# A change to a kernel

A Trainium2 kernel in raw Bass. Each change is traced through the code before it is run; then its result is given, and at the end why.

## The inputs

From the reference program:

~~~python
kernel_name = 'mk_seq_preln_d4_jaxref_r8_4e0b3b'
~~~

The reference program's inputs, by name, type and shape:

~~~text
L0_attn_x: float32 [16, 512, 128]
L0_attn_qkv_w: float32 [128, 384]
L0_attn_qkv_b: float32 [384]
L0_attn_out_w: float32 [128, 128]
L0_attn_out_b: float32 [128]
L0_attn_norm1_w: float32 [128]
L0_attn_norm2_w: float32 [128]
L0_attn_mlp_w1: float32 [128, 512]
L0_attn_mlp_b1: float32 [512]
L0_attn_mlp_w2: float32 [512, 128]
L0_attn_mlp_b2: float32 [128]
L0_ffn_W_r: float32 [128, 128]
L0_ffn_W_k: float32 [128, 128]
L0_ffn_W_v: float32 [128, 128]
L0_ffn_mu_r: float32 [128]
L0_ffn_mu_k: float32 [128]
L1_attn_Wq: float32 [128, 16, 64]
L1_attn_Wkv_down: float32 [128, 32]
L1_attn_Wk_up: float32 [32, 16, 64]
L1_attn_Wv_up: float32 [32, 16, 64]
L1_attn_Wout: float32 [16, 64, 128]
L1_ffn_router_w0: float32 [128, 32]
L1_ffn_wg0: float32 [32, 128, 64]
L1_ffn_wu0: float32 [32, 128, 64]
L1_ffn_wd0: float32 [32, 64, 128]
L1_ffn_router_w1: float32 [128, 32]
L1_ffn_wg1: float32 [32, 128, 64]
L1_ffn_wu1: float32 [32, 128, 64]
L1_ffn_wd1: float32 [32, 64, 128]
L2_attn_Wq: float32 [128, 128]
L2_attn_bq: float32 [128]
L2_attn_Wk: float32 [128, 128]
L2_attn_bk: float32 [128]
L2_attn_Wv: float32 [128, 128]
L2_attn_bv: float32 [128]
L2_attn_Wo: float32 [128, 128]
L2_attn_bo: float32 [128]
L2_ffn_router_w: float32 [8, 128]
L2_ffn_expert_weights: float32 [8, 128, 128]
L3_attn_norm_w: float32 [128]
L3_attn_in_proj_w: float32 [772, 128]
L3_attn_conv_w: float32 [512, 4]
L3_attn_conv_b: float32 [512]
L3_attn_dt_bias: float32 [4]
L3_attn_A_log: float32 [4]
L3_attn_D_param: float32 [4]
L3_attn_gate_w: float32 [256]
L3_attn_out_proj_w: float32 [128, 256]
L3_ffn_gamma1: float32 [128]
L3_ffn_Wq: float32 [128, 128]
L3_ffn_bq: float32 [128]
L3_ffn_Wdown: float32 [128, 64]
L3_ffn_bdown: float32 [64]
L3_ffn_Wup: float32 [64, 256]
L3_ffn_bup: float32 [256]
L3_ffn_Wo: float32 [128, 128]
L3_ffn_bo: float32 [128]
L3_ffn_gamma2: float32 [128]
L3_ffn_Wg: float32 [128, 8]
L3_ffn_bg: float32 [8]
L3_ffn_We: float32 [8, 128, 128]
~~~

## The kernel

This version passes the check below. Parts that the changes do not touch are left out, as marked.

~~~python
from contextlib import ExitStack
import numpy as np
import concourse.bass as bass
from concourse import mybir
ALU = mybir.AluOpType
ACT = mybir.ActivationFunctionType
AX = mybir.AxisListType.X
F32 = mybir.dt.float32
BF16 = mybir.dt.bfloat16
U32 = mybir.dt.uint32
SEQS, T, D = 16, 512, 128
TAPS = 4
PAD = TAPS - 1
P = 128
NT = T // P
PAIR = (0, 1)
H = 16
DH = D // H
# ... lines 19 to 21 left out
NE1, HID = 32, 64
NE2 = 8
# ... lines 24 to 28 left out
def program(nc, dram, x_in, out, scratch):
    with ExitStack() as ctx:
        def sb(name, shape, dt=F32):
            return ctx.enter_context(nc.sbuf_tensor(name, shape, dt))
# ... lines 33 to 35 left out
        W = {name: sb("w_" + name, list(dram[name].shape), dram[name].dtype)[:] for name in resident}
# ... lines 37 to 42 left out
        X = pair_sb("x", [P, NT, D])
# ... lines 44 to 54 left out
        NMAX = [sb(f"nmax{i}", [P, HG]) for i in range(4)]
# ... lines 56 to 64 left out
        bank = [ctx.enter_context(nc.psum_tensor(f"bank{i}", [P, 512], F32)) for i in range(8)]
        def pb(q, b):
            return bank[4 * q + b][:]
        def pb3(q, b, n=4):
            return bank[4 * q + b][:].rearrange("p (t d) -> p t d", t=n)
        at = 0
# ... lines 71 to 75 left out
        class Signals(dict):
            def __missing__(self, name):
                if len(self) == len(pool_of_signals):
                    pool_of_signals.append(ctx.enter_context(nc.semaphore(f"signal{len(self)}")))
# ... lines 80 to 148 left out
        mo_lg = [cut(q, 0, 8, NE1) for q in PAIR]
        mo_ex = [cut(q, 256, 8, NE1) for q in PAIR]
        mo_m8 = [cut(q, 512, 8, 8) for q in PAIR]
        mo_i8 = [cut(q, 576, 8, 8) for q in PAIR]
        mo_if = [cut(q, 640, 8, 8) for q in PAIR]
        mo_w = [cut(q, 704, 4, 8) for q in PAIR]
        mo_c = [cut(q, 736, 8, NE1) for q in PAIR]
        mo_t = [cut(q, 992, 8, NE1) for q in PAIR]
        mo_c3 = [cut(q, 1248, 8 * 48) for q in PAIR]
        mo_ct = [cut(q, 1632, 512) for q in PAIR]
# ... lines 159 to 178 left out
        ident, ident_b = W["ident"], W["ident_b"]
        sg = Signals()
# ... lines 181 to 184 left out
        with nc.Fori(0, SEQS // 2) as pair:
            for first, last in PARTS:
                sg = Signals()
                with nc.Block(no_gpsimd_drain=True) as block:
                    @block.sync
                    def _(sp):
                        for q in PAIR if first == 0 else ():
                            src = x_in[bass.ds(pair, 1), q].rearrange("b (t p) d -> p (b t) d", p=P)
                            sp.dma_start(X[q][:], src).then_inc(sg[f"x_loaded{q}"], 16)
# ... lines 194 to 218 left out
                        for q in PAIR if last == LAYERS else ():
                            dst = out[bass.ds(pair, 1), q].rearrange("b (t p) d -> p (b t) d", p=P)
                            sp.wait_ge(sg["layers_done"], q + 1)
                            sp.dma_start(dst, X[q][:]).then_inc(sg["x_stored"], 16)
# ... lines 223 to 245 left out
                                    pool.memset(at_stack[m // 2][row:row + 32], 0.0).then_inc(sg["l2_pads"], 1)
                                    pool.wait_ge(sg["l2_pads"], m + 1)
                    @block.vector
# ... lines 249 to 255 stand in the diff
                            dve.wait_ge(sg["dve_order"], chain[0])
                        def rstd():
                            norm[0] += 1
                            dve.wait_ge(sg["rstd_ready"], norm[0])
                        def layernorm_stats(q):
                            for t in range(NT):
                                i = dve.bn_stats(BS[q][:, t], X[q][:, t])
# ... lines 263 to 266 left out
                        def layernorm_apply(q, ready):
                            rstd()
                            for t in range(NT):
                                i = dve.tensor_scalar(A[q][:, t], X[q][:, t], MV[q][:, t, 0:1], RS[q][:, t:t + 1],
# ... lines 271 to 283 left out
                        def attention(tag):
                            def divide(c):
# ... lines 286 to 288 left out
                                dve.tensor_tensor(at_y[q][j], bank[6][:], F[q][:, PAD:],
                                                  ALU.mult).then_inc(sg[tag + "_y"], 1)
                            to_divide = None
                            for unit, block, used, ended in STEPS:
                                if unit is not None:
# ... lines 294 to 297 left out
                                    s = bank[k % 3][:, 0:P * (i + 1) * len(heads)]
# ... lines 299 to 301 left out
                                if block is not None and not on_act(block[0]):
# ... lines 303 to 306 left out
                                    dve.tensor_copy(PT[b % 3][:].rearrange("p t d -> p (t d)"),
                                                    bank[3 + b % 3][:]).then_inc(sg[tag + "_probt_dve"], 1)
                                if block is not None and block[1:] == (0, 0):
# ... lines 310 to 313 left out
                                    dve.reciprocal(at_rec, at_sum[:, c % 2]).then_inc(sg[tag + "_rec"], 1)
# ... lines 315 to 318 left out
                        def l0_attention():
# ... lines 320 to 327 left out
                            for q in PAIR:
                                dve.memset(l0_st[q][:, :, :, H * (DH + 1):], 0.0)
                                for half in range(2):
                                    dve.wait_ge(sg["l0_kv_mm"], 2 * q + half + 1)
                                    kv = pb3(q, 2 + half, 2)
                                    bias = W["l0_bkv"].unsqueeze(1)
# ... lines 334 to 349 left out
                            for q in PAIR:
                                for c in range(NT - 1):
                                    dve.wait_ge(sg["l0_state_mm"], (NT - 1) * q + c + 1)
                                    s_ps = pb(q, c)[:, 0:2 * H * (DH + 1)].rearrange("p (s c) -> p s c", s=2)
                                    bd = W["l0_diag"].unsqueeze(1).broadcast_to([P, 2, H * (DH + 1)])
# ... lines 355 to 361 left out
                            def divide(c):
                                q, j = divmod(c, HG)
                                dve.wait_ge(sg["l0_norm_mm"], c + 1)
                                dve.tensor_scalar(l0_rec, bank[7][:], 1e-6, None, ALU.add).then_inc(sg["l0_norm"], 1)
                                dve.wait_ge(sg["l0_norm"], c + 1)
                                done(dve.reciprocal(l0_rec, l0_rec))
                                dve.tensor_tensor(l0_y[q][j], l0_y[q][j], l0_rec, ALU.mult).then_inc(sg["l0_ctx"], 1)
                                dve.wait_ge(sg["l0_ctx"], c + 1)
                            for n in range(NT * QUARTETS):
# ... lines 371 to 373 left out
                                dve.tensor_tensor(PT[n % 3][:], bank[n % 3][:].rearrange("p (g t) -> p g t", g=HG),
                                                  W["l0_mask"].unsqueeze(1).broadcast_to([P, HG, P]),
# ... lines 376 to 379 left out
                            for q in PAIR:
                                done(dve.tensor_tensor(HR[q][:], A[q][:],
                                                       W["l0_bo"].unsqueeze(1).broadcast_to([P, NT, D]), ALU.add))
# ... lines 383 to 385 left out
                            for q in PAIR:
                                rms_apply(q, HR[q], B[q], "l0_b2")
                                done(dve.tensor_tensor(X[q][:], X[q][:], HR[q][:], ALU.add))
                                done(dve.tensor_tensor(X[q][:], X[q][:],
                                                       W["l0_b2"].unsqueeze(1).broadcast_to([P, NT, D]), ALU.add))
                            for q in PAIR:
                                dve.wait_ge(sg["l0_mlp_mm"], q + 1)
                                done(dve.tensor_tensor(X[q][:], X[q][:], pb3(q, 1), ALU.add))
                                layernorm_stats(q)
                        def l0_channel_mix():
# ... lines 396 to 408 left out
                            for q in PAIR:
# ... lines 410 to 412 left out
                                done(dve.scalar_tensor_tensor(X[q][:], B[q][:], 0.5, X[q][:], ALU.mult, ALU.add))
                                layernorm_stats(q)
                        def l1_attention():
# ... lines 416 to 423 left out
                            attention("l1")
                            for q in PAIR:
# ... lines 426 to 447 stand in the diff
                            return idx, w
                        def onehots(q, c, tmp, idx, w0, w1, n_e, g):
                            iota = W["iota"][:, 0:n_e].unsqueeze(1).broadcast_to([P, g, n_e])
                            dve.tensor_tensor(c, iota, idx[:, 0:g, 0:1].broadcast_to([P, g, n_e]), ALU.is_equal)
                            done(dve.tensor_tensor(tmp, iota, idx[:, 0:g, 1:2].broadcast_to([P, g, n_e]), ALU.is_equal))
                            dve.tensor_tensor(c, c, w0.unsqueeze(2).broadcast_to([P, g, n_e]), ALU.mult)
                            done(dve.tensor_tensor(tmp, tmp, w1.unsqueeze(2).broadcast_to([P, g, n_e]), ALU.mult))
                            done(dve.tensor_tensor(c, c, tmp, ALU.add))
                        def thirds(c, c3, ready):
                            done(dve.tensor_copy(c3[:, :, 0], c))
                            done(dve.tensor_tensor(c, c, c3[:, :, 0], ALU.subtract))
                            done(dve.tensor_copy(c3[:, :, 1], c))
                            done(dve.tensor_tensor(c, c, c3[:, :, 1], ALU.subtract))
                            dve.tensor_copy(c3[:, :, 2], c).then_inc(sg[ready], 1)
# ... lines 462 to 477 stand in the diff
                                    dve.wait_ge(sg["m_silu"], k + 1)
                                    dve.wait_ge(sg["m_up"], k + 1)
                                    done(dve.tensor_tensor(mo_h[k % 3], mo_silu[k % 3], bank[2 + k % 2][:], ALU.mult))
                                    dve.wait_ge(sg["m_b"], k + 1)
                                    dve.tensor_tensor(mo_h[k % 3], mo_h[k % 3], bank[4 + k % 2][:],
                                                      ALU.mult).then_inc(sg["m_h"], 1)
                            for q in PAIR:
                                dve.wait_ge(sg["m_back_mm"], q + 1)
                                done(dve.tensor_tensor(X[q][:], X[q][:], pb3(q, 0), ALU.add))
                        def l2_attention():
# ... lines 488 to 491 left out
                            for q in PAIR:
                                for s, (bias, table) in enumerate((("l2_bk", "l2_rope_k"), ("l2_bq", "l2_rope_q"))):
                                    dve.wait_ge(sg["l2_qk_mm"], 2 * q + s + 1)
                                    done(dve.scalar_tensor_tensor(at_kq[q][s], pb(q, s), W[bias], W[table],
                                                                  ALU.add, ALU.mult))
                                    thirds(at_kq[q][s].unsqueeze(1), at_parts[q][:, s].unsqueeze(1), "l2_parts")
                                dve.wait_ge(sg["l2_v_mm"], q + 1)
                                dve.memset(at_va[q][:, :, D:], 0.0)
                                dve.tensor_tensor(at_va[q][:, :, 0:D], pb3(q, 2), W["l2_bv"].unsqueeze(1).broadcast_to(
                                    [P, NT, D]), ALU.add).then_inc(sg["l2_v"], 1)
                            attention("l2")
                            for q in PAIR:
                                done(dve.tensor_tensor(X[q][:], X[q][:],
                                                       W["l2_bo"].unsqueeze(1).broadcast_to([P, NT, D]), ALU.add))
                                dve.wait_ge(sg["l2_out_mm"], q + 1)
                                done(dve.tensor_tensor(X[q][:], X[q][:], pb3(q, 1), ALU.add))
                                layernorm_stats(q)
                        def gated_input(q, e, k, tag, used):
                            dve.wait_ge(sg[tag + "_weights"], k + 1)
                            if e >= 2:
                                dve.wait_ge(sg[tag + "_up"], used)
                            dve.tensor_tensor(mo_fb[q][:, e % 2], F[q][:, PAD:], pb(q, 1 + e % 2),
                                              ALU.mult).then_inc(sg[tag + "_fb"], 1)
# ... lines 515 to 549 stand in the diff
                                rms_stats(q, A[q][:], B[q][:])
                            for q in PAIR:
                                rms_apply(q, A[q], B[q], "l3_b")
                            for q in PAIR:
# ... lines 554 to 556 left out
                                done(dve.tensor_tensor(dtr, pb(q, 3)[:, 0:NT * NH3].rearrange("p (t h) -> p t h", t=NT),
                                                       W["l3_dtb"].unsqueeze(1).broadcast_to([P, NT, NH3]), ALU.add))
                                done(dve.tensor_scalar(neg, dtr, -1.0, None, ALU.mult))
                                dve.tensor_tensor(neg, neg, dtr, ALU.min).then_inc(sg["l3_absdt"], 1)
                            for q in PAIR:
# ... lines 562 to 565 left out
                                dve.tensor_tensor(da, dt, neg_a[:].unsqueeze(1).broadcast_to([P, NT, NH3]),
# ... lines 567 to 577 left out
                                for t in range(NT):
                                    xh = ma_xt[q][:, t].rearrange("p (h c) -> p h c", h=NH3)
                                    dve.tensor_tensor(ma_y[q][:, t], ma_xt[q][:, t], W["l3_d"], ALU.mult)
                                    dve.tensor_tensor(ma_xd[q][:, t].rearrange("p (h c) -> p h c", h=NH3), xh,
                                                      sm[:, 2, 4 * t:4 * t + 4].unsqueeze(2).broadcast_to([P, NH3, HP3]),
# ... lines 583 to 585 left out
                                for t in range(NT):
                                    i = dve.tensor_tensor(ma_xt[q][:, t].rearrange("p (h c) -> p h c", h=NH3),
                                                          ma_xd[q][:, t].rearrange("p (h c) -> p h c", h=NH3),
                                                          sm[:, 9, 4 * t:4 * t + 4].unsqueeze(2).broadcast_to([P, NH3, HP3]),
# ... lines 590 to 592 left out
                            for t in range(NT):
                                for q in PAIR:
# ... lines 595 to 597 left out
                                    dve.tensor_tensor(PT[q][:], PR[q][:].rearrange("p (h t) -> p h t", h=NH3),
                                                      pb(q, 1)[:, 0:P].unsqueeze(1).broadcast_to([P, NH3, P]),
                                                      ALU.mult).then_inc(sg["l3_w"], 1)
                                    if t > 0:
                                        ec = sm[:, 7, 4 * t:4 * t + 4].unsqueeze(2).broadcast_to([P, NH3, HP3])
# ... lines 603 to 610 left out
                                    if t < NT - 1:
# ... lines 612 to 616 left out
                                        else:
                                            et = sm[:, 8, 4 * t:4 * t + 4].unsqueeze(2).broadcast_to([P, NH3, HP3])
# ... lines 619 to 633 left out
                        def l3_ffn():
# ... lines 635 to 672 left out
                            def gate(q):
                                lg = mo_lg[q][:, 0:NT, 0:NE2]
# ... lines 675 to 681 left out
                            def gate_weights(q):
                                lg = mo_lg[q][:, 0:NT, 0:NE2]
# ... lines 684 to 703 left out
                            def experts(q, numbers):
                                for e in numbers:
                                    gated_input(q, e, NE2 * q + e, "f", NE2 * q + e - 1)
# ... lines 707 to 714 left out
                            for q in PAIR:
                                if q == 1:
                                    experts(1, range(NE2))
                                dve.wait_ge(sg["f_up"], NE2 * (q + 1))
                                dve.tensor_tensor(X[q][:], X[q][:], pb3(q, 3), ALU.add).then_inc(sg["layers_done"], 1)
# ... lines 720 to 723 left out
                    def _(act):
                        top = [0]
                        def to_f(q, wait, n, ready, scale=1.0, b=0):
                            act.wait_ge(sg[wait], n)
                            act.activation(F[q][:, PAD:], pb(q, b), ACT.Copy, scale=scale).then_inc(sg[ready], 1)
                        def attention(tag):
                            for unit, block, used, ended in STEPS:
                                if unit is not None:
# ... lines 732 to 739 left out
                                    for u, g in enumerate(heads):
                                        e = act.activation(at_pr[k % len(at_pr)][:, u * w:(u + 1) * w],
                                                           bank[k % 3][:, u * w:(u + 1) * w], ACT.Exp,
                                                           bias=NMAX[k % 4][:, u:u + 1],
                                                           accum_out=at_sum[:, c % 2, HG * i + g:HG * i + g + 1])
                                    e.then_inc(sg[tag + "_exp"], 1)
                                if block is not None and on_act(block[0]):
# ... lines 747 to 750 left out
                                    act.activation(PT[b % 3][:].rearrange("p t d -> p (t d)"), bank[3 + b % 3][:],
                                                   ACT.Copy).then_inc(sg[tag + "_probt_act"], 1)
                                if ended is not None:
# ... lines 754 to 756 left out
                                    act.activation(F[ended // HG][:, PAD:], bank[7][:], ACT.Copy
                                                   ).then_inc(sg[tag + "_rec_rows"], 1)
                        def top2_exp(q, ex, w):
                            top[0] += 1
                            act.wait_ge(sg["top_shift"], top[0])
                            act.activation(ex, ex, ACT.Exp)
                            act.activation(w, w, ACT.Exp).then_inc(sg["top_exp"], 1)
                        def l0_attention():
                            for q in PAIR:
                                to_f(q, "l0_turn", q + 1, "l0_f", W["l0_n1"][:, 0:1])
                            for q in PAIR:
                                act.wait_ge(sg["l0_k_mm"], q + 1)
                                act.activation(l0_k[q], pb(q, 0), ACT.Relu, bias=W["l0_bk"][:, 0:1]
                                               ).then_inc(sg["l0_k"], 1)
                                act.wait_ge(sg["l0_q_mm"], q + 1)
                                act.activation(l0_q[q], pb(q, 1), ACT.Relu, bias=W["l0_bq"][:, 0:1]
                                               ).then_inc(sg["l0_q"], 1)
                            for c in range(QUARTETS + 2):
                                if c >= 2:
                                    act.wait_ge(sg["l0_av"], NT * (c - 1))
                                    act.activation(l0_y[(c - 2) // HG][(c - 2) % HG], bank[5 + c % 2][:], ACT.Copy
                                                   ).then_inc(sg["l0_y"], 1)
                                if c < QUARTETS:
                                    q, j = divmod(c, HG)
                                    act.wait_ge(sg["l0_k"], q + 1)
                                    for g in range(HG):
                                        h = HG * g + j
                                        act.activation(l0_km[c % 2][g], l0_k[q], ACT.Copy,
# ... lines 785 to 787 left out
                            for q in PAIR:
                                for m in range(4):
                                    act.wait_ge(sg["l0_up_mm"], 4 * q + m + 1)
                                    act.activation(l0_gelu[q][:, m], pb(q, 2 + m % 2), ACT.Gelu_apprx_tanh,
                                                   bias=W["l0_b1"][:, m:m + 1]).then_inc(sg["l0_gelu"], 1)
# ... lines 793 to 801 left out
                        def l1_attention():
                            for q in PAIR:
                                to_f(q, "l1_turn", q + 1, "l1_f")
                            for q in PAIR:
                                for g in range(HG):
                                    act.wait_ge(sg["l1_q_mm"], q * HG + g + 1)
                                    act.activation(at_q[q][:, g], pb(q, g % 2), ACT.Copy,
                                                   scale=HD1 ** -0.5).then_inc(sg["l1_q"], 1)
                            attention("l1")
# ... lines 811 to 823 stand in the diff
                                    act.wait_ge(sg["m_gate"], k + 1)
# ... lines 825 to 830 stand in the diff
                        def l2_attention():
                            for q in PAIR:
                                to_f(q, "l2_turn", q + 1, "l2_f", b=3)
                            attention("l2")
                        def small_ct(q, tag):
                            act.wait_ge(sg[tag + "_ct_mm"], q + 1)
                            act.activation(mo_ct[q].bitcast(BF16)[0:24, 0:T], pb(q, 2).bitcast(BF16)[0:24, 0:T],
                                           ACT.Copy).then_inc(sg[tag + "_ct"], 1)
                        def l2_moe():
                            for q in PAIR:
# ... lines 841 to 847 stand in the diff
                                to_f(q, "l3_turn_b", q + 1, "l3_f", W["l3_nw"][:, 0:1])
                            for q in PAIR:
                                act.wait_ge(sg["l3_absdt"], q + 1)
                                act.activation(ma_sm[q][:, 10], ma_sm[q][:, 1], ACT.Exp).then_inc(sg["l3_expdt"], 1)
                            for q in PAIR:
                                act.wait_ge(sg["l3_expdt"], q + 1)
                                act.activation(ma_sm[q][:, 1], ma_sm[q][:, 10], ACT.Ln, bias=1.0).then_inc(sg["l3_ln"], 1)
                            for q in PAIR:
                                for c in range(4):
                                    act.wait_ge(sg["l3_xb_mm"], 4 * q + c + 1)
                                    act.activation(ma_xc[q][:, c], pb(q, c % 2), ACT.Silu,
                                                   bias=W["l3_cb"][:, c:c + 1]).then_inc(sg["l3_xc"], 1)
# ... lines 860 to 876 left out
                            for q in PAIR:
                                for c in range(2):
                                    act.wait_ge(sg["l3_yt_mm"], 2 * q + c + 1)
                                    act.activation(ma_xc[q][:, c], pb(q, c), ACT.Copy,
                                                   scale=W["l3_gw"][:, c:c + 1]).then_inc(sg["l3_yt"], 1)
                        def l3_ffn():
                            for q in PAIR:
                                to_f(q, "f_turn", q + 1, "f_f", W["l3f_g1"][:, 0:1])
                            for q in PAIR:
                                act.wait_ge(sg["f_down_mm"], q + 1)
                                act.activation(ht_dt[q][0:64], pb(q, 0)[0:64], ACT.Identity,
                                               bias=W["l3f_bd"][0:64, 0:1]).then_inc(sg["f_dt"], 1)
# ... lines 889 to 891 left out
                            for q in PAIR:
# ... lines 893 to 895 left out
                                act.activation(mo_lg[q][:, 0:NT, 0:NE2], mo_lg[q][:, 0:NT, 0:NE2],
# ... lines 897 to 902 left out
                    def _(pe):
# ... lines 904 to 908 left out
                        def tokens_by(q, b, w, width, at=0, k=P, last=True):
# ... lines 910 to 919 left out
                        def attention(tag, scores, values):
                            for unit, block, used, ended in STEPS:
# ... lines 922 to 935 left out
                                if block is not None:
# ... lines 937 to 941 left out
                                    for g in range(HG):
                                        k, u = unit_of(c, i, g)
                                        at = P * (u * (i + 1) + m)
# ... lines 945 to 971 left out
                        def l0_attention():
# ... lines 973 to 999 left out
                            for n in range(units + 3):
# ... lines 1001 to 1011 left out
                                if 2 <= n < units + 2:
# ... lines 1013 to 1020 left out
                                    for s in range(2 if c else 0):
                                        for g in range(HG):
                                            at = (DH + 1) * (HG * g + j)
                                            pe.matmul(out_of[g], l0_st[q][:, c - 1, s, at:at + 32], l0_qcs[q][:, s, tok],
                                                      start=False, stop=False, skip_group_check=True)
                                    for g in range(HG):
                                        at = (DH + 1) * (H * c + HG * g + j)
# ... lines 1028 to 1106 left out
                        def l1_moe():
                            for q in PAIR:
                                turn(q, A[q], "m_a", q + 1, "m_turn")
# ... lines 1110 to 1126 stand in the diff
                                            pe.wait_ge(sg["m_silu"], k - 1)
                                        pe.matmul(bank[k % 2][:], W["mo_wg"][:, n * P:(n + 1) * P], F[q][:, PAD:], start=True,
                                                  stop=True).then_inc(sg["m_gate"], 1)
                                        if k >= 2:
                                            pe.wait_ge(sg["m_h"], k - 1)
                                        pe.matmul(bank[2 + k % 2][:], W["mo_wu"][:, n * P:(n + 1) * P], F[q][:, PAD:],
                                                  start=True, stop=True).then_inc(sg["m_up"], 1)
                                        g, p = n // (NE1 // 2), n % (NE1 // 2)
                                        pe.matmul(bank[4 + k % 2][:], W["sel32"][:, p * P:(p + 1) * P],
                                                  mo_ct[q].bitcast(BF16)[0:96, g * T:(g + 1) * T], start=True,
                                                  stop=True).then_inc(sg["m_b"], 1)
                                    if n >= 2:
                                        k = q * NE1 + n - 2
                                        pe.wait_ge(sg["m_h"], k + 1)
                                        pe.matmul(bank[6 + q][:], W["mo_wd"][:, (n - 2) * P:(n - 1) * P], mo_h[k % 3],
                                                  start=(n == 2), stop=(n == NE1 + 1),
# ... lines 1143 to 1148 left out
                        def l2_attention():
# ... lines 1150 to 1167 left out
                            for q in PAIR:
                                pe.wait_ge(sg["l2_y"], 2 * HG)
                                for t in range(NT):
                                    for j in range(HG):
                                        i = pe.matmul(pb3(q, 1)[:, t], at_y[q][j][:, t * P:(t + 1) * P],
# ... lines 1173 to 1187 stand in the diff
                                                  stop=(e == NE2), skip_group_check=True)
                                i.then_inc(sg[tag + "_up"], 1)
                        def small_turn(q, tag):
                            pe.wait_ge(sg[tag + "_c3"], q + 1)
                            c3 = mo_c3[q][:, 0:NT * 12].bitcast(BF16).rearrange("p (g e) -> p g e", e=24)
                            for t in range(NT):
                                i = pe.transpose(pb(q, 2).bitcast(BF16)[0:24, t * P:(t + 1) * P], c3[:, t], ident_b)
                            i.then_inc(sg[tag + "_ct_mm"], 1)
                        def l2_moe():
                            for q in PAIR:
                                turn(q, A[q], "n_a", q + 1, "n_turn")
                            for q in PAIR:
                                pe.wait_ge(sg["n_f"], q + 1)
# ... lines 1201 to 1211 stand in the diff
                            for q in PAIR:
                                pe.wait_ge(sg["l3_f"], q + 1)
                                tokens_by(q, 3, W["l3_win"][:, 768:772], NH3).then_inc(sg["l3_dt_mm"], 1)
# ... lines 1215 to 1244 left out
                            for t in range(NT):
                                tok = slice(t * P, (t + 1) * P)
                                for q in PAIR:
# ... lines 1248 to 1256 left out
                                    pe.matmul(pb(q, 0), W["neg_tri"],
                                              sm[:, 3, NH3 * t:NH3 * (t + 1)].unsqueeze(2).broadcast_to([P, NH3, P]),
                                              start=False, stop=False, skip_group_check=True)
                                    pe.matmul(pb(q, 0), ident_b, W["mask_tb"].unsqueeze(1).broadcast_to([P, NH3, P]),
# ... lines 1261 to 1300 left out
                        def l3_ffn():
# ... lines 1302 to 1319 left out
                            def gate(q):
                                turn(q, B[q], "f_b2", q + 1, "f_turn3")
                                pe.wait_ge(sg["f_f3"], q + 1)
# ... lines 1323 to 1329 stand in the diff
                            output(1)
                            pe.wait_ge(sg["f_ct"], 1)
                            experts(0, (0, 1, 2))
                            gate(1)
                            experts(0, (3, 4, 5))
                            small_turn(1, "f")
                            experts(0, (6, 7, 8))
                            pe.wait_ge(sg["f_ct"], 2)
                            experts(1, range(NE2 + 1))
# ... lines 1339 to 1341 left out
                numbers = sorted(s.num for s in pool_of_signals)
                assert numbers == list(range(numbers[0], numbers[-1] + 1)), numbers
                nc.vector.sem_clear(range(numbers[0], numbers[-1] + 1))
# ... lines 1345 to 1350 left out
def unit_of(c, i, g):
    n, heads = next((n, heads) for n, (tile, heads) in enumerate(UNITS) if tile == i and g in heads)
    return len(UNITS) * c + n, heads.index(g)
def last_block(k):
    c, n = divmod(k, len(UNITS))
    return len(BLOCKS) * c + BLOCKS.index((UNITS[n][0], UNITS[n][0]))
# ... lines 1357 to 1367 left out
    ended = [u[0] // len(BLOCKS) if u and u[1:] == BLOCKS[-1] else None for u in used]
    return list(zip(made + [None] * AV_LAG, turned + [None] * AV_LAG, used, ended))
AV_LAG = 2
# ... lines 1371 to 1376 stand in the diff
def tables():
    f4 = np.float32
# ... lines 1379 to 1381 left out
    c = {"ident": np.eye(P, dtype=f4), "ident_b": np.eye(P).astype(bf)}
# ... lines 1383 to 1397 left out
    c["iota"] = np.broadcast_to(np.arange(NE1), (P, NE1)).astype(f4)
# ... lines 1399 to 1405 left out
    sel32 = np.zeros((3, NE1, NE1 // 2, P))
    for p in range(NE1 // 2):
# ... lines 1408 to 1410 left out
    sel8 = np.zeros((3, NE2, NE2, P))
    for e in range(NE2):
# ... lines 1413 to 1415 left out
def kernel(**inputs):
# ... lines 1417 to 1446 left out
    for s in "gu":
        a["mo_w" + s] = np.concatenate([g[f"L1_ffn_w{s}{i}"].transpose(1, 0, 2).reshape(D, -1) for i in range(2)], 1)
# ... lines 1449 to 1483 left out
~~~

## The check

Each version is built for the chip and then run in the instruction-level simulator with its race detector on. The run must end, and the outputs must be finite and agree with the reference within bounds. A version can fail by a data race, a semaphore race, a deadlock, NaN or inf, wrong values, a read of memory that it has not written, or a refusal by the build. The simulator fills memory that was never written with NaN and refuses most reads of bytes that still belong to an earlier tile. The race detector takes semaphore waits and drains, with what follows from them, as order. Queue order serves between TensorE's matmuls and transposes, except in the row-tile case below; on another engine it does not order a compute instruction's write after an earlier compute instruction's read, whatever the distance. It also counts as data races, when nothing orders them, two engines on one PSUM bank and 32-partition quadrant, reads included; two matmuls from different row tiles of one tiling mode into one bank and quadrant; and two Pool instructions in which different Q7 cores both read or both write the same 16 partitions, the cores being counted from each operand's start partition. A wait on an engine's compute instruction covers its earlier compute instructions. Most reads of SBUF or PSUM bytes last written under another tensor's name are refused, padding included.

## Change 1, to the kernel above

~~~diff
--- before.py
+++ after.py
@@ -249,7 +249,7 @@
                     def _(dve):
                         chain = [0]
                         norm = [0]
-                        counts = {}
+                        tops = [0]
                         def done(ins):
                             chain[0] += 1
                             ins.then_inc(sg["dve_order"], 1)
@@ -426,22 +426,23 @@
                                 dve.wait_ge(sg["l1_out_mm"], q + 1)
                                 done(dve.tensor_tensor(X[q][:], X[q][:], pb3(q, 2), ALU.add))
                                 layernorm_stats(q)
-                        def top2(q, lg, n_e, groups, renorm):
-                            m8, i8, idx, w = mo_m8[q], mo_i8[q].bitcast(U32), mo_if[q], mo_w[q]
+                        def top2(q, lg, groups):
+                            m8, i8 = mo_m8[q], mo_i8[q].bitcast(U32)
                             for r in range(groups):
                                 i = dve.max(m8[:, r], lg[:, r])
                             done(i)
                             for r in range(groups):
                                 i = dve.max_index(i8[:, r], m8[:, r], lg[:, r])
                             done(i)
-                            g = groups
+                        def top2_weights(q, lg, n_e, g):
+                            m8, i8, idx, w = mo_m8[q], mo_i8[q].bitcast(U32), mo_if[q], mo_w[q]
                             ex = mo_ex[q][:, 0:g, 0:n_e]
                             dve.tensor_tensor(ex, lg, m8[:, 0:g, 0:1].broadcast_to([P, g, n_e]), ALU.subtract)
                             dve.tensor_tensor(w[:, 3, 0:g], m8[:, 0:g, 1], m8[:, 0:g, 0],
                                               ALU.subtract).then_inc(sg["top_shift"], 1)
                             done(dve.tensor_copy(idx[:, 0:g], i8[:, 0:g]))
-                            counts["top"] = counts.get("top", 0) + 1
-                            dve.wait_ge(sg["top_exp"], counts["top"])
+                            tops[0] += 1
+                            dve.wait_ge(sg["top_exp"], tops[0])
                             done(dve.tensor_reduce(w[:, 0, 0:g], ex, AX, ALU.add))
                             done(dve.reciprocal(w[:, 0, 0:g], w[:, 0, 0:g]))
                             done(dve.tensor_tensor(w[:, 1, 0:g], w[:, 0, 0:g], w[:, 3, 0:g], ALU.mult))
@@ -462,16 +463,24 @@
                         def l1_moe():
                             for q in PAIR:
                                 layernorm_apply(q, "m_a")
-                            for q in PAIR:
+                            def find(q):
                                 dve.wait_ge(sg["m_logits_mm"], q + 1)
                                 done(dve.tensor_copy(mo_lg[q], pb(q, 1)[:, 0:8 * NE1].rearrange("p (g e) -> p g e", g=8)))
-                                idx, w = top2(q, mo_lg[q], NE1, 8, False)
+                                top2(q, mo_lg[q], 8)
+                            def weigh(q):
+                                idx, w = top2_weights(q, mo_lg[q], NE1, 8)
                                 done(dve.tensor_scalar(w[:, 0:2], w[:, 0:2], 0.5, None, ALU.mult))
-                                onehots(q, mo_c[q], mo_t[q], idx, w[:, 0], w[:, 1], NE1, 8)
+                            def place(q):
+                                onehots(q, mo_c[q], mo_t[q], mo_if[q], mo_w[q][:, 0], mo_w[q][:, 1], NE1, 8)
                                 thirds(mo_c[q], mo_c3[q].bitcast(BF16).rearrange("p (g s e) -> p g s e", s=3, e=NE1),
                                        "m_c3")
+                            find(0)
+                            weigh(0)
+                            place(0)
                             for q in PAIR:
                                 for n in range(NE1):
+                                    if q == 0 and n in MOE_ROUTING:
+                                        (find, weigh, place)[MOE_ROUTING.index(n)](1)
                                     k = q * NE1 + n
                                     if k >= 3:
                                         dve.wait_ge(sg["m_down"], k - 2)
@@ -515,35 +524,51 @@
                         def l2_moe():
                             for q in PAIR:
                                 layernorm_apply(q, "n_a")
-                            for q in PAIR:
+                            def find(q):
                                 lg = mo_lg[q][:, 0:NT, 0:NE2]
                                 dve.wait_ge(sg["n_logits_mm"], q + 1)
                                 done(dve.tensor_copy(lg, pb(q, 1)[:, 0:NT * NE2].rearrange("p (t e) -> p t e", t=NT)))
-                                idx, w = top2(q, lg, NE2, NT, True)
-                                p0, p1, t2 = w[:, 0, 0:NT], w[:, 1, 0:NT], w[:, 2, 0:NT]
-                                t3 = w[:, 3, 0:NT]
-                                done(dve.tensor_tensor(t2, p0, p1, ALU.add))
-                                done(dve.tensor_scalar(t2, t2, 1e-6, None, ALU.add))
-                                done(dve.reciprocal(t2, t2))
-                                w0, w1 = w[:, 0, 4:8], w[:, 1, 4:8]
-                                dve.tensor_tensor(w0, p0, t2, ALU.mult)
-                                done(dve.tensor_tensor(w1, p1, t2, ALU.mult))
+                                top2(q, lg, NT)
+                            def weigh(q):
+                                idx, w = top2_weights(q, mo_lg[q][:, 0:NT, 0:NE2], NE2, NT)
+                                p0, p1, total, bias = (w[:, r, 0:NT] for r in range(4))
+                                w0, w1 = w[:, 0, NT:2 * NT], w[:, 1, NT:2 * NT]
+                                done(dve.tensor_tensor(total, p0, p1, ALU.add))
+                                done(dve.tensor_scalar(total, total, 1e-6, None, ALU.add))
+                                done(dve.reciprocal(total, total))
+                                dve.tensor_tensor(w0, p0, total, ALU.mult)
+                                done(dve.tensor_tensor(w1, p1, total, ALU.mult))
                                 dve.tensor_tensor(p0, p0, w0, ALU.mult)
                                 done(dve.tensor_tensor(p1, p1, w1, ALU.mult))
-                                done(dve.tensor_tensor(t3, p0, p1, ALU.add))
-                                done(dve.tensor_tensor(X[q][:], X[q][:], t3.unsqueeze(2).broadcast_to([P, NT, D]),
+                                done(dve.tensor_tensor(bias, p0, p1, ALU.add))
+                                done(dve.tensor_tensor(X[q][:], X[q][:], bias.unsqueeze(2).broadcast_to([P, NT, D]),
                                                        ALU.add))
-                                c = mo_c[q][:, 0:NT, 0:NE2]
-                                onehots(q, c, mo_t[q][:, 0:NT, 0:NE2], idx, w0, w1, NE2, NT)
+                            def place(q):
+                                c, w = mo_c[q][:, 0:NT, 0:NE2], mo_w[q]
+                                onehots(q, c, mo_t[q][:, 0:NT, 0:NE2], mo_if[q], w[:, 0, NT:2 * NT],
+                                        w[:, 1, NT:2 * NT], NE2, NT)
                                 thirds(c, mo_c3[q][:, 0:NT * 12].bitcast(BF16).rearrange("p (g s e) -> p g s e", s=3, e=NE2),
                                        "n_c3")
-                            for e in range(NE2):
-                                for q in PAIR:
-                                    gated_input(q, e, 2 * e + q, "n", 2 * (e - 2) + q + 1)
-                            for q in PAIR:
-                                dve.wait_ge(sg["n_up"], 2 * NE2 - 1 + q)
+                            def experts(q, numbers):
+                                for e in numbers:
+                                    gated_input(q, e, NE2 * q + e, "n", NE2 * q + e - 1)
+                            def add(q):
+                                dve.wait_ge(sg["n_up"], NE2 * (q + 1))
                                 done(dve.tensor_tensor(X[q][:], X[q][:], pb3(q, 3), ALU.add))
                                 layernorm_stats(q)
+                            find(0)
+                            weigh(0)
+                            place(0)
+                            find(1)
+                            experts(0, (0, 1))
+                            weigh(1)
+                            experts(0, (2, 3, 4))
+                            place(1)
+                            experts(0, (5, 6, 7))
+                            experts(1, (0, 1))
+                            add(0)
+                            experts(1, range(2, NE2))
+                            add(1)
                         def l3_mamba():
                             for q in PAIR:
                                 layernorm_apply(q, None)
@@ -811,13 +836,12 @@
                         def l1_moe():
                             for q in PAIR:
                                 to_f(q, "m_turn", q + 1, "m_f")
-                            for q in PAIR:
-                                top2_exp(q, mo_ex[q], mo_w[q][:, 3])
-                            for q in PAIR:
-                                for g in range(2):
-                                    act.wait_ge(sg["m_ct_mm"], 2 * q + g + 1)
-                                    act.activation(mo_ct[q].bitcast(BF16)[0:96, g * T:(g + 1) * T],
-                                                   pb(q, 2 + g).bitcast(BF16)[0:96, 0:T], ACT.Copy).then_inc(sg["m_ct"], 1)
+                            def combine_weights(q):
+                                act.wait_ge(sg["m_ct_mm"], q + 1)
+                                act.activation(mo_ct[q].bitcast(BF16)[0:96, :], bank[7][:].bitcast(BF16)[0:96, :],
+                                               ACT.Copy).then_inc(sg["m_ct"], 1)
+                            top2_exp(0, mo_ex[0], mo_w[0][:, 3])
+                            combine_weights(0)
                             for q in PAIR:
                                 for n in range(NE1):
                                     k = q * NE1 + n
@@ -825,6 +849,10 @@
                                     if k >= 3:
                                         act.wait_ge(sg["m_h"], k - 2)
                                     act.activation(mo_silu[k % 3], bank[k % 2][:], ACT.Silu).then_inc(sg["m_silu"], 1)
+                                    if k == MOE_ROUTING[1] - 1:
+                                        top2_exp(1, mo_ex[1], mo_w[1][:, 3])
+                                    if k == MOE_TURN:
+                                        combine_weights(1)
                             for q in PAIR:
                                 act.wait_ge(sg["m_down"], NE1 * (q + 1))
                                 act.activation(mo_acc[q], bank[6 + q][:], ACT.Copy).then_inc(sg["m_acc"], 1)
@@ -841,7 +869,6 @@
                                 to_f(q, "n_turn", q + 1, "n_f")
                             for q in PAIR:
                                 top2_exp(q, mo_ex[q][:, 0:NT, 0:NE2], mo_w[q][:, 3, 0:NT])
-                            for q in PAIR:
                                 small_ct(q, "n")
                         def l3_mamba():
                             for q in PAIR:
@@ -1110,17 +1137,20 @@
                             for q in PAIR:
                                 pe.wait_ge(sg["m_f"], q + 1)
                                 tokens_by(q, 1, W["mo_router"], 2 * NE1).then_inc(sg["m_logits_mm"], 1)
-                            for q in PAIR:
+                            def turn_weights(q):
                                 pe.wait_ge(sg["m_c3"], q + 1)
                                 c3 = mo_c3[q].bitcast(BF16).rearrange("p (g e) -> p g e", e=96)
                                 for g in range(2):
                                     for t in range(NT):
-                                        i = pe.transpose(pb(q, 2 + g).bitcast(BF16)[0:96, t * P:(t + 1) * P],
-                                                         c3[:, 2 * t + g], ident_b)
-                                    i.then_inc(sg["m_ct_mm"], 1)
-                            pe.wait_ge(sg["m_ct"], 4)
-                            for q in PAIR:
+                                        at = g * T + t * P
+                                        i = pe.transpose(bank[7][:].bitcast(BF16)[0:96, at:at + P], c3[:, 2 * t + g], ident_b)
+                                i.then_inc(sg["m_ct_mm"], 1)
+                            turn_weights(0)
+                            for q in PAIR:
+                                pe.wait_ge(sg["m_ct"], q + 1)
                                 for n in range(NE1 + 2):
+                                    if q == 0 and n == MOE_TURN:
+                                        turn_weights(1)
                                     if n < NE1:
                                         k = q * NE1 + n
                                         if k >= 2:
@@ -1173,15 +1203,15 @@
                                                       W["l2_wo4"][:, j], start=(j == 0), stop=(j == HG - 1),
                                                       skip_group_check=True)
                                 i.then_inc(sg["l2_out_mm"], 1)
-                        def expert_step(q, e, count, tag, weights):
+                        def expert_step(q, e, tag, weights):
                             if e < NE2:
                                 if e >= 2:
-                                    pe.wait_ge(sg[tag + "_fb"], count(e - 2))
+                                    pe.wait_ge(sg[tag + "_fb"], NE2 * q + e - 1)
                                 pe.matmul(pb(q, 1 + e % 2), W["sel8"][:, e * P:(e + 1) * P],
                                           mo_ct[q].bitcast(BF16)[0:24, 0:T], start=True,
                                           stop=True).then_inc(sg[tag + "_weights"], 1)
                             if e >= 1:
-                                pe.wait_ge(sg[tag + "_fb"], count(e - 1))
+                                pe.wait_ge(sg[tag + "_fb"], NE2 * q + e)
                                 for t in range(NT):
                                     i = pe.matmul(pb3(q, 3)[:, t], mo_fb[q][:, (e - 1) % 2, t * P:(t + 1) * P],
                                                   weights[:, (e - 1) * P:e * P], start=(e == 1 and t == 0),
@@ -1201,11 +1231,9 @@
                                 tokens_by(q, 1, W["l2f_router"], NE2).then_inc(sg["n_logits_mm"], 1)
                             for q in PAIR:
                                 small_turn(q, "n")
-                            for q in PAIR:
                                 pe.wait_ge(sg["n_ct"], q + 1)
-                            for e in range(NE2 + 1):
-                                for q in PAIR:
-                                    expert_step(q, e, lambda m: 2 * m + q + 1, "n", W["l2f_we"])
+                                for e in range(NE2 + 1):
+                                    expert_step(q, e, "n", W["l2f_we"])
                         def l3_mamba():
                             for q in PAIR:
                                 turn(q, B[q], "l3_b", q + 1, "l3_turn_b")
@@ -1323,7 +1351,7 @@
                                 tokens_by(q, 1, W["l3f_wg"], NE2).then_inc(sg["f_gate_mm"], 1)
                             def experts(q, steps):
                                 for e in steps:
-                                    expert_step(q, e, lambda m: NE2 * q + m + 1, "f", W["l3f_we"])
+                                    expert_step(q, e, "f", W["l3f_we"])
                             output(0)
                             gate(0)
                             small_turn(0, "f")
@@ -1371,6 +1399,8 @@
 STEPS = steps()
 PRODUCTS = (3, 2, 1)
 STACK_LOADS = sum(PRODUCTS) + len(PRODUCTS)
+MOE_ROUTING = (3, 6, 9)
+MOE_TURN = 14
 SETUP_ONLY = ("l3_cw", "l1_wq_t", "l1_wk_t", "l1_wv_t", "l1_wout")
 def on_act(b):
     return b % 10 in (2, 5, 8)
~~~

### Trace

1. The hunks in order.
   - DVE setup: `counts` becomes `tops = [0]`.
   - `top2` is split into `top2` (max, max_index into `mo_m8`, `mo_i8`) and `top2_weights` (`mo_ex`, `mo_w`, `mo_if`, `top_shift`, `top_exp`).
   - DVE `l1_moe`: `find`, `weigh` and `place` for q=0 run first. For q=1 they run inside the expert loop at n = 3, 6, 9. Touches `pb(q, 1)`, `mo_lg`, `mo_c3`, `m_c3`.
   - DVE `l2_moe`: the same split, with experts ordered q by q; touches `n_fb`, `n_up`.
   - ACT `l1_moe`: `combine_weights` copies all columns of `bank[7]`, partitions 0 to 95, to `mo_ct[q]`; q=1 work follows silu k=5 and k=14.
   - ACT `l2_moe`: the two loops merge.
   - PE `l1_moe`: `turn_weights` transposes into `bank[7]`; q=1 at n=14; `m_ct` counts 2 instead of 4.
   - PE `expert_step` and `l2_moe`: counts become `NE2 * q + e`.
   - Constants `MOE_ROUTING = (3, 6, 9)` and `MOE_TURN = 14`.

2. `tops`. Each DVE block starts `tops` at 0, and `sg = Signals()` is fresh for each part. `top2_weights` raises `top_shift`, then waits `top_exp` at 1, 2, .... ACT's `top[0]` counts the same way. For L1 both sides run q=0 then q=1. The counts agree.

3. Intermediate values kept between split calls. `find(1)` leaves `mo_m8[1]`, `mo_i8[1]` and `mo_lg[1]`; `weigh(1)` reads these. `place(1)` reads `mo_if[1]` and `mo_w[1]`. All are cut by q, and `weigh(0)` names only q=0 cuts. Each chained result ends in `done`, whose helper waits `dve_order`. `max` and `max_index` are issued in groups with `done` on the last, and a wait on a compute instruction covers the engine's earlier compute instructions. Nothing is lost between the calls in SBUF.

4. Does the new L1 placement deadlock? DVE reaches `weigh(1)` before iteration 6, having raised `m_h` to 6. ACT's silu k=5 needs `m_h` ≥ 3 and `m_gate` ≥ 6, then `top2_exp(1)` waits `top_shift` ≥ 2, which `weigh(1)` raises before waiting `top_exp` ≥ 2. `place(1)` runs before DVE iteration 9. PE at n=14 waits `m_c3` ≥ 2; what DVE needs before it is m_b of k ≤ 8, already issued. ACT's `combine_weights(1)` follows silu k=14, whose `m_gate` ≥ 15 is issued by PE just after `turn_weights(1)`. No cycle appears.

5. `bank[7]` as transpose target. Eight transposes at `g * T + t * P` reach bf16 column 1024, which is 2 KiB, exactly one bank, in even contiguous runs. q=0's are read by ACT, and PE waits `m_ct` ≥ 1 before the loop, hence before `turn_weights(1)` overwrites the bank. For q=0 the down products use `bank[6]`. For q=1 they use `bank[7]`, starting after `m_ct` ≥ 2. `mo_ct[1]` is likewise read only after that wait. This bank is covered.

6. Where do q=1's logits stay until `find(1)`? PE issues `tokens_by(q, 1, W["mo_router"], 2 * NE1)` and `find` reads `pb(q, 1)[:, 0:8 * NE1]`. With `return bank[4 * q + b][:]`, `pb(1, 1)` is bank 5. The expert loop writes `pe.matmul(bank[4 + k % 2][:], W["sel32"]...`, all 128 partitions and 512 columns, with `start=True`. For odd k that is bank 5. The question is whether PE waits for `find(1)` before k=1.

   PE by hand, q=0:
   - n=0, k=0: banks 0, 2, 4, with no wait after `m_ct` ≥ 1.
   - n=1, k=1: banks 1, 3, 5, also with no wait, since both guards require k ≥ 2.
   - n=2, k=2: `m_silu` ≥ 1, `m_h` ≥ 1, banks 0, 2, 4; then the down step for k=0.
   - n=3, k=3: `m_silu` ≥ 2, `m_h` ≥ 2, banks 1, 3, 5.

   `m_ct` ≥ 1 follows `place(0)` only; `find(1)` has not been issued by then. The former code waited `m_ct` ≥ 4, which followed both copies of the logits; that cover is gone.

7. DVE by hand. Iteration n=1 waits `m_b` ≥ 2 and multiplies by bank 5, so the logits are already overwritten before DVE comes to n=3. Iteration n=2 uses bank 4. At n=3, `find(1)` waits `m_logits_mm` ≥ 2, met long before, and copies bank 5 columns 0 to 255. Those columns hold k=1's broadcast weights or k=3's. The logits are lost on every schedule.

8. Is that read also unordered? PE's k=3 write into bank 5 waits only on `m_h` ≥ 2, raised at the end of DVE's iteration n=1, and `m_silu` ≥ 2 from ACT. Neither follows `find(1)`, which comes after iteration n=2. In the other direction, `find(1)` comes after DVE waits up to `m_b` ≥ 3 (k=2); `m_b` ≥ 4, which would announce k=3's write, is waited only after `find(1)`. So a VectorE read and a TensorE write of bank 5, on the same quadrants and columns, have no order between them. The Trainium skill's PSUM page states that two engines on one bank and quadrant at once raise a collision, with no arbitration by the chip. No semaphore closes this.

9. Correction check on k=5: it waits `m_h` ≥ 4, which follows iteration n=3 and so `find(1)`. Only k=3 is unordered with the read; k=1 is ordered, but before the read, which is the wrong side.

10. `l2_moe`. q=0's experts use `pb(0, 1)`, `pb(0, 2)` and `pb(0, 3)`, banks 1 to 3, while q=1's logits lie in bank 5; DVE runs `find(1)` before any expert. PE's q=1 step e=0 writes bank 5 after `n_ct` ≥ 2, which follows `place(1)`. `small_turn(1)` uses bank 6, and ACT reads it before e=1 overwrites it.
    `gated_input` for e waits `n_up` ≥ 8q+e-1, the product of expert e-2, matching the two `mo_fb` slots. PE's `n_fb` waits 8q+e-1 and 8q+e name experts e-2 and e-1. ACT's merged order is `top2_exp(0)`, `small_ct(0)`, `top2_exp(1)`, `small_ct(1)`, and DVE's `place(0)` precedes `weigh(1)`. This part closes.

11. The L3 gate lines that may call helpers are left out, and nothing is charged to them. Two faults stem from bank 5: an unordered read against PE's k=3 write, present on every schedule, and overwritten logits giving wrong routing for q=1. The race detector meets the first while running; wrong values would be seen only when outputs are compared. The forecast is a data race between DVE's `find(1)` copy and the `sel32` matmul of k=3.

Verdict before the run: it fails with a data race (chance of passing: 3 in 100).

### Result

The version failed with a data race.

~~~text
PsumBankConflict: PSUM bank conflict (core 0): DVE READ(bank5) and the earlier PE WRITE(bank5) both use PSUM bank 5, partitions 0-31, and nothing orders them: the earlier instruction is PE instruction #1705 and engine DVE is only synchronized with PE instructions through #1701.
Prior Instruction I-4658 :  PE Matmult out=[dt.float32@bank5_set:[[512, 128], [1, 512]]] in=[dt.bfloat16@arena0_set+3264:[[14336, 96], [1, 512]], dt.bfloat16@w_sel32_set+384:[[2048, 96], [1, 128]]] start_tensor_calc=True stop_tensor_calc=True tile_size=(128, 128) tile_position=(0, 0)  update:S[signal50]++1
Current Instruction I-1268 : DVE TensorCopy wait:S[signal44]>=2 out=[dt.float32@arena1_set:[[7168, 128], [1, 256]]] in=[dt.float32@bank5_set:[[512, 128], [1, 256]]]  update:S[signal5]++1
~~~

## Trying a fix

Steps 6 to 8 found this fault. The DVE TensorCopy waiting on signal44 >= 2 is `find(1)` reading bank 5; PE #1705 is an expert-loop matmul with `w_sel32`, beyond #1701. With q=1's logits left in bank 5, a repair must copy them before PE's k=1, not merely order k=3.

~~~diff
--- before.py
+++ after.py
@@ -464,7 +464,8 @@
                             for q in PAIR:
                                 layernorm_apply(q, "m_a")
-                            def find(q):
+                            for q in PAIR:
                                 dve.wait_ge(sg["m_logits_mm"], q + 1)
                                 done(dve.tensor_copy(mo_lg[q], pb(q, 1)[:, 0:8 * NE1].rearrange("p (g e) -> p g e", g=8)))
+                            def find(q):
                                 top2(q, mo_lg[q], 8)
                             def weigh(q):
~~~

Both logit copies now precede `place(0)`, whose `m_c3` increment PE awaits in `turn_weights(0)` before any expert matmul. That orders bank 5's read before k=1, while `find(1)`, `weigh(1)` and `place(1)` keep their places in the loop. No count changes. `mo_lg[1]` must now survive iterations 0 to 2; an overlap with tiles cut in left-out lines, or a later fault hidden by the first, remains the risk. Chance of passing: 87 in 100.

The patched version passed the check.

The run confirms that the patched version passes the whole check; it was not run on a chip. The patch cures the fault: both logits copies precede `place(0)`, so k=1 can overwrite bank 5 harmlessly. It gives up only the late copy, as q=0's top-2 search now follows the wait for q=1's logits. Putting q=1's copy just before `place(0)` would also order it, untested.

## Why change 1 failed

The deciding rule is the check's: two engines on one PSUM bank and quadrant need an order. The PSUM page of the Trainium skill makes simultaneous access a collision error. Before the change, `pe.wait_ge(sg["m_ct"], 4)` followed both logits copies and protected bank 5. On a chip q=1 would be routed wrongly regardless (not run): k=1 has already overwritten the logits, in order, before the read.

The trace in hindsight. The forecast was right. Step 6 decided it by mapping `pb(1, 1)` to bank 5 and setting it against `bank[4 + k % 2]`; step 8 named the unordered pair.

The second fault, step 7's lost logits, had already happened when the run stopped at the race, but the run did not come to the comparison of outputs that would show it. The patched version does not have it, since its copy precedes k=1's write. Its pass also agrees with the closings in steps 4, 5 and 10 for the simulator, as it keeps the same routing points, `bank[7]` turn and `l2_moe` order. Step 11 set aside left-out gate lines and rested nothing on them.

To carry over. When a change delays one sequence's work into another's loop and narrows a wait, list each PSUM bank the delayed work still has to read. Check that every write to that bank in the loop is ordered against that read, and after it where it would overwrite the data to be read, starting with the first trips, where guards that start only at k >= 2 are absent and later ones may wait on too small a count.
